# A change to a kernel

A Trainium2 kernel in raw Bass. Each change is traced through the code before it is run; then its result is given, and at the end why.

## The inputs

From the reference program:

~~~python
kernel_name = 'mk_conv_preact_d1_conv_nchw256_r4_664ca6'
_drawn_inputs = setup_inputs
def setup_inputs(seed: int=0):
    np.random.seed(seed)
    _w = jnp.asarray
    def _rec_inputs():
        import jax
        import jax.numpy as jnp
        _gk = jax.random.key(seed)
        x = -0.0003929 + 0.9999 * jax.random.normal(jax.random.fold_in(_gk, 1), (16, 64, 16, 16), jnp.float32)
        return x
    x = _rec_inputs()
    def _L0_conv_setup():
        import jax, jax.numpy as jnp
        import numpy as np
        HEADS = 8
        DIM_HEAD = 16
        DIM = 64
        HIDDEN = HEADS * DIM_HEAD
        EPS = 1e-05
        def group_norm(x, w, b, groups, eps=EPS):
            B, C, H, W = x.shape
            xg = x.reshape(B, groups, C // groups, H, W)
            mu = xg.mean(axis=(2, 3, 4), keepdims=True)
            var = xg.var(axis=(2, 3, 4), keepdims=True)
            xg = (xg - mu) * jax.lax.rsqrt(var + eps)
            x = xg.reshape(B, C, H, W)
            return x * w[None, :, None, None] + b[None, :, None, None]
        key = jax.random.key(seed)
        ks = jax.random.split(key, 4)
        B, H, W = (16, 16, 16)
        x = jax.random.normal(ks[0], (B, DIM, H, W), dtype=jnp.float32)
        qkv_w = jax.random.normal(ks[1], (3 * HIDDEN, DIM), dtype=jnp.float32) * 0.02
        qkv_b = jnp.zeros((3 * HIDDEN,), dtype=jnp.float32)
        out_w = jax.random.normal(ks[2], (DIM, HIDDEN), dtype=jnp.float32) * 0.02
        out_b = jnp.zeros((DIM,), dtype=jnp.float32)
        gn1_w = jnp.ones((DIM,), dtype=jnp.float32)
        gn1_b = jnp.zeros((DIM,), dtype=jnp.float32)
        gn2_w = jnp.ones((DIM,), dtype=jnp.float32)
        gn2_b = jnp.zeros((DIM,), dtype=jnp.float32)
        return {'x': x, 'gn1_w': gn1_w, 'gn1_b': gn1_b, 'qkv_w': qkv_w, 'qkv_b': qkv_b, 'out_w': out_w, 'out_b': out_b, 'gn2_w': gn2_w, 'gn2_b': gn2_b}
    _L0_conv_all = _L0_conv_setup()
    _L0_conv_in = {k: v for k, v in _L0_conv_all.items() if k in ('gn1_w', 'gn1_b', 'qkv_w', 'qkv_b', 'out_w', 'out_b', 'gn2_w', 'gn2_b')}
    del _L0_conv_all
    return {'x': x, 'L0_conv_gn1_w': _L0_conv_in['gn1_w'], 'L0_conv_gn1_b': _L0_conv_in['gn1_b'], 'L0_conv_qkv_w': _L0_conv_in['qkv_w'], 'L0_conv_qkv_b': _L0_conv_in['qkv_b'], 'L0_conv_out_w': _L0_conv_in['out_w'], 'L0_conv_out_b': _L0_conv_in['out_b'], 'L0_conv_gn2_w': _L0_conv_in['gn2_w'], 'L0_conv_gn2_b': _L0_conv_in['gn2_b']}
def setup_inputs(seed=0):
    import zlib
    import numpy as np
    out = dict(_drawn_inputs(seed))
    spreads = {'L0_conv_gn1_w': (1.0, 0.6),
     'L0_conv_gn1_b': (0.0, 0.507),
     'L0_conv_qkv_b': (0.0, 0.1),
     'L0_conv_out_b': (0.0, 0.1),
     'L0_conv_gn2_w': (1.0, 0.2),
     'L0_conv_gn2_b': (0.0, 0.1)}
    factors = {'L0_conv_qkv_w': 3.233}
    for name, (base, spread) in spreads.items():
        noise = np.random.default_rng([zlib.crc32(name.encode()), seed]).standard_normal(out[name].shape)
        drawn = base * np.exp(spread * noise) if base else spread * noise
        out[name] = jnp.asarray(drawn.astype(out[name].dtype))
    for name, factor in factors.items():
        out[name] = (out[name] * factor).astype(out[name].dtype)
    return out
~~~

## The kernel

This version passes the check below. Parts that the changes do not touch are left out, as marked.

~~~python
import numpy as np
import concourse.bass as bass
import concourse.mybir as mybir
from contextlib import ExitStack
F32 = mybir.dt.float32
F32R = mybir.dt.float32r
ALU = mybir.AluOpType
ACT = mybir.ActivationFunctionType
AX = mybir.AxisListType
IMAGES, CHANNELS, SIDE = 16, 64, 16
PIX = SIDE * SIDE
HEADS, DIM = 8, 16
HIDDEN = HEADS * DIM
PAIRS = IMAGES // 2
P = 2 * CHANNELS
CHUNKS = PIX // 128
BLOCKS = 2 * CHUNKS
GROUPS = 32
GROUP_CH = CHANNELS // GROUPS
EPS = 1e-5
QSCALE = DIM ** -0.5
LOADED = ((0, 1), (1, 2), (2, 4), (4, 8))
GROUPED = ((0, 1), (1, 2), (2, 4), (4, 8))
DMA = 16
GN1_W, GN1_B, OUT_B, GN2_W, GN2_B, LOW_ROW, PARAMS = range(7)
TILE = 64
TILES = HIDDEN // TILE
CENTER, AVG_IMAGE, MATRICES = slice(0, P), slice(P, 2 * P), 2 * P + TILE
HEAD_MASK = slice(2 * P, 2 * P + TILE)
Q, KV = slice(0, HIDDEN), slice(HIDDEN, 3 * HIDDEN)
FOLDS = CHANNELS + 1
IMAGE_SIZE = CHANNELS * PIX
EARLY = 2
SUMMED = ((2, 4), (6, 8))
WARM = (7, 5, 11, 2, 4)
def attention_kernel(nc, x, params, weights, b_qkv, matrices, out):
    ctx = ExitStack()
    with ctx:
        def sb(name, shape, dt=F32):
            return ctx.enter_context(nc.sbuf_tensor(name, shape, dt))
        def sem(name):
            return ctx.enter_context(nc.semaphore(name))
        def bank(name, shape):
            return ctx.enter_context(nc.psum_tensor(name, shape, F32))
        x_sb = sb("x_sb", [P, PAIRS, PIX])
# ... lines 46 to 49 left out
        w_f, wo_sb = w_all[:, 0:3 * HIDDEN], w_all[:, 3 * HIDDEN:]
        brow = sb("brow", [P, 3 * HIDDEN])
        bhigh = sb("bhigh", [P, 3 * HIDDEN], F32R)
        bsplit = sb("bsplit", [P, 3 * HIDDEN], F32R)
        ones = sb("ones", [P, 128], F32R)
        scales = sb("scales", [P, PIX], F32R)
# ... lines 56 to 64 left out
        pow_in = sb("pow_in", [P, 2, PAIRS])
        rstd = sb("rstd", [P, 2, PAIRS])
        minus_half = sb("minus_half", [P, PAIRS])
        coef_a = sb("coef_a", [P, PAIRS])
        mean_a = sb("mean_a", [P, PAIRS])
        coef_b = sb("coef_b", [P, PAIRS])
        coef_p = sb("coef_p", [P, PAIRS])
        mean_r = sb("mean_r", [P, PAIRS])
        rest0 = sb("rest0", [P, PAIRS])
        xn = sb("xn", [P, 2, PIX])
        kmx = sb("kmx", [128, BLOCKS * HEADS])
        ek = sb("ek", [128, 2, BLOCKS * HIDDEN])
        tree = sb("tree", [128, BLOCKS * HEADS, 8])
        tree2 = sb("tree2", [128, BLOCKS * HEADS, 4])
        tree3 = sb("tree3", [128, BLOCKS * HEADS, 2])
        ks = sb("ks", [128, 2, BLOCKS * HEADS])
        rks = sb("rks", [128, BLOCKS * HEADS])
        vs = sb("vs", [128, 2, BLOCKS * HIDDEN])
        nqmax = sb("nqmax", [HIDDEN, 2, 2])
        eq = sb("eq", [HIDDEN, 3, 2, PIX])
# ... lines 85 to 89 left out
        nb = sb("nb", [P, 2])
        oc = sb("oc", [P, 2, PIX])
        osq = sb("osq", [P, 2, PIX])
        ssq = sb("ssq", [P, 2])
        ve = sb("ve", [P, 2])
        orstd = sb("orstd", [P, 2])
        coef_o = sb("coef_o", [P, 2])
        skip = sb("skip", [P, PAIRS, PIX])
        res = sb("res", [P, PAIRS, PIX])
        kv_ps = [bank(f"kv_ps{u}", [128, 2, CHUNKS, 2, HEADS, DIM]) for u in range(2)]
        q_ps = bank("q_ps", [128, 2, 2, PIX])
        o_ps = [bank(f"o_ps{u}", [128, 512]) for u in range(2)]
        MEAN, VAR = PIX + 2 * TILE, PIX + 2 * TILE + 1
        AVG, OBC = 512 - 2 * PAIRS, 512 - 2 * PAIRS - 1
        gavg_banks = (o_ps[0], o_ps[1], o_ps[0], o_ps[1])
        x_in = [sem(f"x_in{n}") for n in range(len(LOADED))]
        par_in, mats_in, w_in, b_in = (sem(n) for n in ("par_in", "mats_in", "w_in", "b_in"))
        half_ready, b_zero, ones_ready, scales_ready = sem("half_ready"), sem("b_zero"), sem("ones_ready"), sem("scales_ready")
        w_ready, bhigh_ready, b_ready = sem("w_ready"), sem("bhigh_ready"), sem("b_ready")
# ... lines 109 to 111 left out
        xsum_ready, xmean_ready, xsq_ready, xvar_ready = (
            sem("xsum_ready"), sem("xmean_ready"), sem("xsq_ready"), sem("xvar_ready"))
        dev_ready, dev2_ready, gvar_ready = sem("dev_ready"), sem("dev2_ready"), sem("gvar_ready")
        mean_x_ready, scaled_ready = sem("mean_x_ready"), sem("scaled_ready")
        pow_ready, rstd_ready = sem("pow_ready"), sem("rstd_ready")
        pow0_ready, rstd0_ready, mean_r_ready = sem("pow0_ready"), sem("rstd0_ready"), sem("mean_r_ready")
        coef_ready, rest_ready = sem("coef_ready"), sem("rest_ready")
        late_mean_a_ready, late_coef_ready, coef_p_ready = (
            sem("late_mean_a_ready"), sem("late_coef_ready"), sem("coef_p_ready"))
        xn_ready = [sem(f"xn_ready{u}") for u in range(2)]
        kv_done = [sem(f"kv_done{n}") for n in range(2)]
        q_done = [sem(f"q_done{n}") for n in range(2)]
        kmax_ready, ksub_ready, kexp_ready = sem("kmax_ready"), sem("ksub_ready"), sem("kexp_ready")
        tree_step = sem("tree_step")
        ksum_ready, rks_ready, vs_ready = sem("ksum_ready"), sem("rks_ready"), sem("vs_ready")
        qmax_ready, qexp_ready, rq_ready = sem("qmax_ready"), sem("qexp_ready"), sem("rq_ready")
        ctx_done, ctxm_ready, fold_done, fold_ready = (
            sem("ctx_done"), sem("ctxm_ready"), sem("fold_done"), sem("fold_ready"))
        out_done, nb_ready = sem("out_done"), sem("nb_ready")
        ssq_ready, oc_ready, var_done = sem("ssq_ready"), sem("oc_ready"), sem("var_done")
        ve_ready, gn2_ready, coef_o_ready = sem("ve_ready"), sem("gn2_ready"), sem("coef_o_ready")
        skip_ready, res_ready = sem("skip_ready"), sem("res_ready")
        stored = sem("stored")
        def rows(image):
            return slice(image * CHANNELS, (image + 1) * CHANNELS)
        def folded(image):
            return slice(image * FOLDS, (image + 1) * FOLDS)
        def o_of(p):
            if p == PAIRS - 1:
                return kv_ps[(p - 1) % 2][:, 0, :, :, :, :].rearrange("p c t g d -> p (c t g d)")
            return o_ps[p % 2][:]
        def var_of(p):
            if p < PAIRS - 3:
                return o_of(p)[:, VAR:VAR + 1]
            if p < PAIRS - 1:
                return q_ps[:, p % 2, 1, 0:1]
            return kv_ps[p % 2][:, 0, 0, 0, 0, 0:1]
        def context_of(p):
            return o_of(p)[:, PIX:PIX + 2 * TILE].rearrange("p (i d) -> p i d", i=2)
        def there(p):
            return 0 <= p < PAIRS
        def wait(eng, semaphore, value):
            if value > 0:
                eng.wait_ge(semaphore, value)
        def group_of(p):
            return next(g for g, (a, b) in enumerate(GROUPED) if p < b)
        def load_of(p):
            return next(n for n, (a, b) in enumerate(LOADED) if p < b)
        def of(tensor, p):
            return tensor[:, p:p + 1]
        block = ctx.enter_context(nc.Block())
        @block.sync
        def _(sp):
            x_pair = x.rearrange("(p b) c n -> p (b c) n", b=2)
            o_pair = out.rearrange("(p b) c n -> p (b c) n", b=2)
            for n, (a, b) in enumerate(LOADED):
                sp.dma_start(x_sb[:, a:b, :], x_pair[a:b].rearrange("p c n -> c p n")).then_inc(x_in[n], DMA)
                if n == 1:
                    sp.dma_start(w_all[:, 0:3 * HIDDEN + CHANNELS], weights).then_inc(w_in, DMA)
            sp.dma_start(mats[:], matrices).then_inc(mats_in, DMA)
            for p in range(PAIRS):
                sp.wait_ge(res_ready, p + 1)
                sp.dma_start(o_pair[p], res[:, p, :]).then_inc(stored, DMA)
            sp.wait_ge(stored, DMA * PAIRS)
        @block.gpsimd
        def _(pool):
            nc.gpsimd.memset(ones[:].bitcast(F32), 1.0).then_inc(ones_ready, 1)
            nc.gpsimd.memset(minus_half[:], -0.5).then_inc(half_ready, 1)
            nc.gpsimd.memset(scales[:].bitcast(F32), QSCALE).then_inc(scales_ready, 1)
            def first_rstd(g):
                a, b = GROUPED[g]
                pool.wait_ge(pow_ready, g + 1)
                nc.gpsimd.tensor_tensor(rstd[:, 1, a:b], pow_in[:, 1, a:b], minus_half[:, a:b],
                                        ALU.pow).then_inc(rstd_ready, 1)
            def first_residual_rstd(a, b):
                pool.wait_ge(pow0_ready, group_of(b - 1) + 1)
                nc.gpsimd.tensor_tensor(rstd[:, 0, a:b], pow_in[:, 0, a:b], minus_half[:, a:b],
                                        ALU.pow).then_inc(rstd0_ready, 1)
            def group_rstd(g):
                a, b = GROUPED[g]
                pool.wait_ge(pow0_ready, g + 1)
                pool.wait_ge(pow_ready, g + 1)
                nc.gpsimd.tensor_tensor(rstd[:, :, a:b], pow_in[:, :, a:b],
                                        minus_half[:, a:b].unsqueeze(1).broadcast_to([P, 2, b - a]),
                                        ALU.pow).then_inc(rstd_ready, 1)
            def late_coefficients(g):
                a, b = GROUPED[g]
                pool.wait_ge(rstd_ready, g + 1)
                pool.wait_ge(scaled_ready, g + 1)
                pool.wait_ge(par_in, DMA)
                nc.gpsimd.tensor_tensor(mean_a[:, a:b], rstd[:, 1, a:b], scaled_mean[:, a:b],
                                        ALU.mult).then_inc(late_mean_a_ready, 1)
                nc.gpsimd.tensor_scalar(coef_a[:, a:b], rstd[:, 1, a:b], par[:, GN1_W:GN1_W + 1], None, ALU.mult)
                pool.wait_ge(late_mean_a_ready, g - 1)
                nc.gpsimd.tensor_scalar(coef_b[:, a:b], mean_a[:, a:b], par[:, GN1_B:GN1_B + 1], None,
                                        ALU.add).then_inc(late_coef_ready, 1)
            def residual_coefficients():
                pool.wait_ge(rstd0_ready, 2)
                pool.wait_ge(rstd_ready, len(GROUPED))
                pool.wait_ge(mean_x_ready, len(GROUPED))
                nc.gpsimd.tensor_tensor(mean_r[:], rstd[:, 0, :], minus_mean_x[:],
                                        ALU.mult).then_inc(mean_r_ready, 1)
                nc.gpsimd.tensor_scalar(coef_p[:], rstd[:, 0, :], 1.0, None, ALU.add).then_inc(coef_p_ready, 1)
                pool.wait_ge(mean_r_ready, 1)
                nc.gpsimd.tensor_scalar(rest0[:], mean_r[:], par[:, GN2_B:GN2_B + 1], None,
                                        ALU.add).then_inc(rest_ready, 1)
            def key_sums(p):
                r = p % 2
                pool.wait_ge(kexp_ready, p + 1)
                wait(pool, tree_step, 3 * p)
                e = ek[:, r, :].rearrange("p (g d) -> p g d", d=DIM)
                nc.gpsimd.tensor_tensor(tree[:], e[:, :, 0:8], e[:, :, 8:16], ALU.add).then_inc(tree_step, 1)
# ... lines 224 to 226 left out
                pool.wait_ge(tree_step, 3 * p + 2)
                wait(pool, ksum_ready, p)
                nc.gpsimd.tensor_tensor(tree3[:], tree2[:, :, 0:2], tree2[:, :, 2:4],
                                        ALU.add).then_inc(tree_step, 1)
                pool.wait_ge(tree_step, 3 * p + 3)
                wait(pool, rks_ready, p - 1)
                nc.gpsimd.tensor_tensor(ks[:, r, :], tree3[:, :, 0], tree3[:, :, 1],
                                        ALU.add).then_inc(ksum_ready, 1)
            def gn2_scale(p):
                if not there(p):
                    return
                r = p % 2
                pool.wait_ge(ve_ready, p + 1)
                wait(pool, coef_o_ready, p - 1)
                nc.gpsimd.tensor_tensor(orstd[:, r:r + 1], ve[:, r:r + 1], minus_half[:, 0:1],
                                        ALU.pow).then_inc(gn2_ready, 1)
            def residual(p):
                if not there(p):
                    return
                pool.wait_ge(coef_p_ready, 1)
                pool.wait_ge(rest_ready, 1)
                nc.gpsimd.tensor_scalar(skip[:, p, :], x_sb[:, p, :], of(coef_p, p), of(rest0, p),
                                        ALU.mult, ALU.add).then_inc(skip_ready, 1)
# ... lines 250 to 276 left out
        def _(act):
            act.dma_start(par_avg[:], params).then_inc(par_in, DMA)
            act.wait_ge(b_zero, 1)
            act.dma_start(brow[0:97:32, :], b_qkv).then_inc(b_in, DMA)
            act.preload_act_table(ACT.Exp)
            def bias_high():
                act.wait_ge(b_in, DMA)
                nc.scalar.activation(bhigh[:], brow[:], ACT.Copy).then_inc(bhigh_ready, 1)
            def scale_weights():
                act.wait_ge(w_in, DMA)
                nc.scalar.activation(w_f[:, Q], w_f[:, Q], ACT.Copy, scale=QSCALE).then_inc(w_ready, 1)
            def mean_weights():
                nc.scalar.activation(wjunk[:], wo_sb[:, 0:CHANNELS], ACT.Copy, scale=1.0 / IMAGE_SIZE,
                                     accum_out=wo_sb[:, CHANNELS:FOLDS]).then_inc(wsum_ready, 1)
            def raw_sums(n):
                a, b = SUMMED[n]
                act.wait_ge(x_in[load_of(a)], DMA)
                for p in range(a, b):
                    nc.scalar.activation(osq[:, p % 2, :], x_sb[:, p, :], ACT.Copy,
                                         accum_out=xsum[:, 0, p:p + 1]).then_inc(xsum_ready, 1)
                act.wait_ge(xsum_ready, 2 * n + 2)
                nc.scalar.activation(xmv[:, a:b, 0], xsum[:, 0, a:b], ACT.Copy,
                                     scale=1.0 / PIX).then_inc(xmean_ready, 1)
            def raw_squares(n):
                a, b = SUMMED[n]
                act.wait_ge(xmean_ready, n + 1)
                for p in range(a, b):
                    raw_square(p)
                raw_variances(n)
            def raw_square(p):
                nc.scalar.activation(oc[:, p % 2, :], x_sb[:, p, :], ACT.Square, bias=xmv[:, p, 0:1],
                                     scale=-1.0, accum_out=xsum[:, 1, p:p + 1]).then_inc(xsq_ready, 1)
            def raw_variances(n):
                a, b = SUMMED[n]
                act.wait_ge(xsq_ready, 2 * n + 2)
                nc.scalar.activation(xmv[:, a:b, 1], xsum[:, 1, a:b], ACT.Copy,
                                     scale=1.0 / PIX).then_inc(xvar_ready, 1)
            def affine(p):
                if not EARLY <= p < PAIRS:
                    return
                act.wait_ge(late_coef_ready, group_of(p) - 1)
                for image in range(2):
                    wait(act, kv_done[image], p - 1)
                    wait(act, q_done[image], p - 1)
                nc.scalar.activation(xn[:, p % 2, :], x_sb[:, p, :], ACT.Identity, bias=of(coef_b, p),
                                     scale=of(coef_a, p)).then_inc(xn_ready[p % 2], 1)
            def key_exp(p):
                if not there(p):
                    return
                r = p % 2
                act.wait_ge(ksub_ready, p + 1)
                nc.scalar.activation(ek[:, r, :], ek[:, r, :], ACT.Exp).then_inc(kexp_ready, 1)
            def query_exp(p):
                if not there(p):
                    return
                r = p % 2
                act.wait_ge(qmax_ready, p + 1)
                wait(act, out_done, p - 2)
                wait(act, rq_ready, p - 2)
                for image in range(2):
                    last = nc.scalar.activation(eq[:, p % 3, image, :], q_ps[:, image, 0, :], ACT.Exp,
                                                bias=nqmax[:, r, image:image + 1],
                                                accum_out=qs[:, p % 3, image:image + 1])
                last.then_inc(qexp_ready, 1)
            def fold_copy(p):
                if not there(p):
                    return
                r = p % 2
                act.wait_ge(fold_done, 2 * TILES * (p + 1))
                act.wait_ge(rq_ready, p + 1)
                wait(act, out_done, p - 1)
                for image in range(2):
                    last = nc.scalar.activation(fold[:, r, image, :], o_of(p)[:, folded(image)],
                                                ACT.Copy, scale=rq[:, r, image:image + 1])
                last.then_inc(fold_ready, 1)
            def squares(p):
                if not there(p):
                    return
                r = p % 2
                act.wait_ge(out_done, p + 1)
                act.wait_ge(nb_ready, p + 1)
                wait(act, var_done, p - 1)
                nc.scalar.activation(osq[:, r, :], o_of(p)[:, 0:PIX], ACT.Square, bias=of(nb, r),
                                     accum_out=of(ssq, r)).then_inc(ssq_ready, 1)
            def centred(p):
                if not there(p):
                    return
                r = p % 2
                wait(act, res_ready, p - 1)
                nc.scalar.activation(oc[:, r, :], o_of(p)[:, 0:PIX], ACT.Identity,
                                     bias=of(nb, r)).then_inc(oc_ready, 1)
            bias_high()
            scale_weights()
# ... lines 370 to 372 left out
            raw_sums(1)
            act.wait_ge(xmean_ready, 2)
            raw_square(6)
            key_exp(0)
# ... lines 377 to 402 left out
        def _(pe):
            def warm_up(count, to):
                for n in range(count):
                    nc.tensor.matmul(to, ones[:], ones[:].unsqueeze(1).broadcast_to([P, 4, 128]),
                                     start=True, stop=True, skip_group_check=True)
            def group_average(g):
                a, b = GROUPED[g]
                if g != 2:
                    pe.wait_ge(xmv_ready, min(g, 2) + 1)
                if g >= 2:
                    pe.wait_ge(xvar_ready, g - 1)
                    pe.wait_ge(pow_ready, g - 1)
                ins = nc.tensor.matmul(gavg_banks[g][:, AVG:AVG + 2 * (b - a)], avg_group,
                                       xmv[:, a:b, :], start=True, stop=True, skip_group_check=True)
                if g == 3:
                    pe.wait_ge(mats_in, DMA)
                    ins = nc.tensor.matmul(gavg_banks[g][:, OBC:OBC + 1], mats[:, CENTER],
                                           par[:, OUT_B:OUT_B + 1], start=True, stop=True,
                                           skip_group_check=True)
                ins.then_inc(gavg_done, 1)
            def bias(p):
                r = p % 2
                wait(pe, vs_ready, p - 1)
                pe.wait_ge(b_ready, 1)
                for image in range(2):
                    ins = nc.tensor.matmul(kv_ps[r][:, image, :, :, :, :], ones[rows(image), :],
                                           bsplit[rows(image), KV].unsqueeze(1).broadcast_to(
                                               [CHANNELS, CHUNKS, 2 * HIDDEN]),
                                           start=(p > 0), stop=(p == 0), skip_group_check=True)
                    if p == 0:
                        ins.then_inc(kv_done[image], 1)
            def keys_values(p):
                if not there(p):
                    return
                r = p % 2
                pe.wait_ge(xn_ready[r], p // 2 + 1)
                for chunk in range(CHUNKS):
                    for image in range(2):
                        ins = nc.tensor.matmul(kv_ps[r][:, image, chunk, :, :, :],
                                               xn[rows(image), r, chunk * 128:(chunk + 1) * 128],
                                               w_f[rows(image), KV], start=(p == 0 and chunk == 0),
                                               stop=(p > 0 and chunk == CHUNKS - 1), skip_group_check=True)
                        if p > 0 and chunk == CHUNKS - 1:
                            ins.then_inc(kv_done[image], 1)
            def queries(p):
                if not there(p):
                    return
                r = p % 2
                wait(pe, qexp_ready, p)
                pe.wait_ge(b_ready, 1)
                pe.wait_ge(w_ready, 1)
                pe.wait_ge(scales_ready, 1)
                for image in range(2):
                    nc.tensor.matmul(q_ps[:, image, 0, :], bsplit[rows(image), Q], scales[rows(image), 0:PIX],
                                     start=True, stop=False, skip_group_check=True)
                for image in range(2):
                    nc.tensor.matmul(q_ps[:, image, 0, :], w_f[rows(image), Q], xn[rows(image), r, :],
                                     start=False, stop=True, skip_group_check=True).then_inc(q_done[image], 1)
            def context(p):
                if not there(p):
                    return
                r = p % 2
                pe.wait_ge(vs_ready, p + 1)
                if p < PAIRS - 1:
                    wait(pe, ve_ready, p - 1)
                if p < 2:
                    pe.wait_ge(pow_ready, p + 3)
                if p == 1:
                    pe.wait_ge(obc_ready, 1)
                for image in range(2):
                    for chunk in range(CHUNKS):
                        for t in range(TILES):
                            part = slice(t * TILE, (t + 1) * TILE)
                            blk = (image * CHUNKS + chunk) * HIDDEN
                            cols = slice(blk + t * TILE, blk + (t + 1) * TILE)
                            ins = nc.tensor.matmul(context_of(p)[part, image, :], vs[:, r, cols], ek[:, r, cols],
                                                   start=(image == 0 and chunk == 0), stop=(chunk == CHUNKS - 1),
                                                   skip_group_check=True)
                            if image == 1 and chunk == CHUNKS - 1:
                                ins.then_inc(ctx_done, 1)
            def folds(p):
                if not there(p):
                    return
                pe.wait_ge(ctxm_ready, p + 1)
                wait(pe, wsum_ready, 1)
                for image in range(2):
                    for t in range(TILES):
                        part = slice(t * TILE, (t + 1) * TILE)
                        nc.tensor.matmul(o_of(p)[part, folded(image)], ctxm[part, p % 2, image, :], wo_sb[part, :],
                                         start=(image == 0), stop=True,
                                         skip_group_check=True).then_inc(fold_done, 1)
            def means(p):
                if not there(p):
                    return
                r = p % 2
                pe.wait_ge(fold_ready, p + 1)
                for image in range(2):
                    nc.tensor.matmul(o_of(p)[rows(image), MEAN:MEAN + 1],
                                           qs[:, p % 3, image:image + 1].broadcast_to([HIDDEN, CHANNELS]),
                                           fold[:, r, image, CHANNELS:FOLDS], start=True, stop=True,
                                           skip_group_check=True)
            def outputs(p):
                if not there(p):
                    return
                r = p % 2
                pe.wait_ge(fold_ready, p + 1)
                pe.wait_ge(qexp_ready, p + 1)
                for image in range(2):
                    ins = nc.tensor.matmul(o_of(p)[rows(image), 0:PIX], fold[:, r, image, 0:CHANNELS],
                                           eq[:, p % 3, image, :], start=True, stop=True, skip_group_check=True)
                ins.then_inc(out_done, 1)
            def variance(p):
                if not there(p):
                    return
                r = p % 2
                pe.wait_ge(ssq_ready, p + 1)
                if p < PAIRS - 3:
                    pe.wait_ge(oc_ready, p + 1)
                elif p < PAIRS - 1:
                    pe.wait_ge(qexp_ready, PAIRS)
                else:
                    pe.wait_ge(vs_ready, PAIRS)
                nc.tensor.matmul(var_of(p), mats[:, AVG_IMAGE], of(ssq, r),
                                 start=True, stop=True, skip_group_check=True).then_inc(var_done, 1)
            early = kv_ps[1][:, 0, :, :, :, :]
            pe.wait_ge(ones_ready, 1)
            warm_up(WARM[0], early)
            pe.wait_ge(par_in, DMA)
            group_average(0)
            group_average(1)
            warm_up(WARM[1], early)
            pe.wait_ge(w_in, DMA)
            keys_values(0)
            bias(0)
            group_average(2)
            bias(1)
            keys_values(1)
            queries(0)
            pe.wait_ge(pow_ready, 2)
            warm_up(WARM[2], o_ps[1][:])
            queries(1)
            bias(2)
            group_average(3)
            keys_values(2)
            context(0)
            for i in range(2, PAIRS - 1):
                folds(i - 2)
                queries(i)
                means(i - 2)
                outputs(i - 2)
                bias(i + 1)
                keys_values(i + 1)
                context(i - 1)
                variance(i - 2)
            folds(PAIRS - 3)
            queries(PAIRS - 1)
            pe.wait_ge(ve_ready, PAIRS - 3)
            warm_up(WARM[3], o_of(PAIRS - 2))
            context(PAIRS - 2)
            means(PAIRS - 3)
            outputs(PAIRS - 3)
            warm_up(WARM[4], kv_ps[0][:, 1, :, :, :, :])
            context(PAIRS - 1)
            folds(PAIRS - 2)
            variance(PAIRS - 3)
            folds(PAIRS - 1)
            means(PAIRS - 2)
            outputs(PAIRS - 2)
            means(PAIRS - 1)
            outputs(PAIRS - 1)
            variance(PAIRS - 2)
            variance(PAIRS - 1)
        @block.vector
        def _(dve):
            nc.vector.memset(brow[:], 0.0).then_inc(b_zero, 1)
            def raw_stats(p):
                dve.wait_ge(x_in[load_of(p)], DMA)
                nc.vector.bn_stats(xstat[:, p, :], x_sb[:, p, :]).then_inc(xstat_ready, 1)
            def channel_moments(p):
                dve.wait_ge(xstat_ready, p + 1 if p < 2 else p - 1)
                ins = nc.vector.bn_aggr(xmv[:, p, :], xstat[:, p, :])
                if p != 4:
                    ins.then_inc(xmv_ready, 1)
            def group_variance(g):
                a, b = GROUPED[g]
                avg = gavg_banks[g][:, AVG:AVG + 2 * (b - a)].rearrange("p (a t) -> p a t", t=2)
                dve.wait_ge(gavg_done, g + 1)
                if g >= 2:
                    dve.wait_ge(xvar_ready, g - 1)
                nc.vector.tensor_tensor(dev[:, a:b], xmv[:, a:b, 0], avg[:, :, 0],
                                        ALU.subtract).then_inc(dev_ready, 1)
                nc.vector.tensor_scalar(minus_mean_x[:, a:b], avg[:, :, 0], -1.0, None,
                                        ALU.mult).then_inc(mean_x_ready, 1)
                dve.wait_ge(dev_ready, g + 1)
                if b - a == 1:
                    nc.vector.tensor_scalar(gvar[:, a:b], dev[:, a:b], dev[:, a:b], avg[:, 0, 1:2], ALU.mult,
                                            ALU.add).then_inc(gvar_ready, 1)
                else:
                    nc.vector.tensor_tensor(dev2[:, a:b], dev[:, a:b], dev[:, a:b],
                                            ALU.mult).then_inc(dev2_ready, 1)
                    dve.wait_ge(dev2_ready, g - 1)
                    nc.vector.tensor_tensor(gvar[:, a:b], dev2[:, a:b], avg[:, :, 1],
                                            ALU.add).then_inc(gvar_ready, 1)
                dve.wait_ge(gvar_ready, g + 1)
                nc.vector.tensor_scalar(pow_in[:, 1, a:b], gvar[:, a:b], 1.0 + EPS, EPS * EPS,
                                        ALU.mult, ALU.add).then_inc(pow_ready, 1)
                nc.vector.tensor_scalar(pow_in[:, 0, a:b], gvar[:, a:b], EPS, None, ALU.add).then_inc(pow0_ready, 1)
                dve.wait_ge(mean_x_ready, g + 1)
                dve.wait_ge(par_in, DMA)
                nc.vector.tensor_scalar(scaled_mean[:, a:b], minus_mean_x[:, a:b], par[:, GN1_W:GN1_W + 1],
                                        None, ALU.mult).then_inc(scaled_ready, 1)
            def group_coefficients(g):
                a, b = GROUPED[g]
                dve.wait_ge(rstd_ready, g + 1)
                dve.wait_ge(scaled_ready, g + 1)
                nc.vector.tensor_scalar(coef_a[:, a:b], rstd[:, 1, a:b], par[:, GN1_W:GN1_W + 1], None, ALU.mult)
                nc.vector.tensor_scalar(coef_b[:, a:b], rstd[:, 1, a:b], scaled_mean[:, a:b],
                                        par[:, GN1_B:GN1_B + 1], ALU.mult, ALU.add).then_inc(coef_ready, 1)
            def affine(p):
                dve.wait_ge(coef_ready, group_of(p) + 1)
                nc.vector.tensor_scalar(xn[:, p, :], x_sb[:, p, :], of(coef_a, p), of(coef_b, p), ALU.mult,
                                        ALU.add).then_inc(xn_ready[p], 1)
            def prepare_bias():
                dve.wait_ge(bhigh_ready, 1)
                nc.vector.scalar_tensor_tensor(out=bsplit[:], in0=bhigh[:].bitcast(F32),
                                               scalar=par[:, LOW_ROW:LOW_ROW + 1], in1=brow[:],
                                               op0=ALU.mult, op1=ALU.add).then_inc(b_ready, 1)
            def spread(t):
                return t.rearrange("p (b g) -> p b g", b=BLOCKS).unsqueeze(3).broadcast_to(
                    [128, BLOCKS, HEADS, DIM])
            def per_head(t):
                return t.rearrange("p (b g d) -> p b g d", b=BLOCKS, g=HEADS)
            def half_of(p, n):
                return kv_ps[p % 2][:].rearrange("p i c t g d -> p (i c) t g d")[:, :, n, :, :]
            def key_max(p):
                if not there(p):
                    return
                for image in range(2):
                    dve.wait_ge(kv_done[image], p + 1)
                wait(dve, ksub_ready, p)
                nc.vector.tensor_reduce(kmx[:], half_of(p, 0), AX.X, ALU.max).then_inc(kmax_ready, 1)
            def key_shift(p):
                if not there(p):
                    return
                r = p % 2
                dve.wait_ge(kmax_ready, p + 1)
                wait(dve, ctx_done, TILES * (p - 1))
                nc.vector.tensor_tensor(per_head(ek[:, r, :]), half_of(p, 0), spread(kmx[:]),
                                        ALU.subtract).then_inc(ksub_ready, 1)
            def query_max(p):
                if not there(p):
                    return
                for image in range(2):
                    dve.wait_ge(q_done[image], p + 1)
                wait(dve, qexp_ready, p - 1)
                nc.vector.tensor_reduce(nqmax[:, p % 2, :], q_ps[:, :, 0, :], AX.X, ALU.max,
                                        negate=True).then_inc(qmax_ready, 1)
            def key_norm(p):
                if not there(p):
                    return
                dve.wait_ge(ksum_ready, p + 1)
                wait(dve, vs_ready, p)
                nc.vector.reciprocal(rks[:], ks[:, p % 2, :]).then_inc(rks_ready, 1)
            def last_key_sums():
                p = PAIRS - 1
                dve.wait_ge(kexp_ready, p + 1)
                dve.wait_ge(rks_ready, p - 1)
                nc.vector.tensor_reduce(ks[:, p % 2, :], ek[:, p % 2, :].rearrange("p (g d) -> p g d", d=DIM),
                                        AX.X, ALU.add).then_inc(ksum_ready, 1)
            def scale_values(p):
                if not there(p):
                    return
                r = p % 2
                dve.wait_ge(rks_ready, p + 1)
                wait(dve, ctx_done, TILES * (p - 1))
                nc.vector.tensor_tensor(per_head(vs[:, r, :]), half_of(p, 1), spread(rks[:]),
                                        ALU.mult).then_inc(vs_ready, 1)
            def query_norm(p):
                if not there(p):
                    return
                r = p % 2
                dve.wait_ge(qexp_ready, p + 1)
                wait(dve, fold_ready, p - 1)
                nc.vector.reciprocal(rq[:, r, :], qs[:, p % 3, :]).then_inc(rq_ready, 1)
            def mask_context(p):
                if not there(p):
                    return
                r = p % 2
                if p == 0:
                    dve.wait_ge(mats_in, DMA)
                dve.wait_ge(ctx_done, TILES * (p + 1))
                wait(dve, fold_done, 2 * TILES * (p - 1))
                nc.vector.tensor_tensor(ctxm[:, p % 2, :, :], context_of(p),
                                        mats[:, HEAD_MASK].unsqueeze(1).broadcast_to([P, 2, TILE]),
                                        ALU.mult).then_inc(ctxm_ready, 1)
            def output_bias():
                dve.wait_ge(gavg_done, 4)
                nc.vector.tensor_copy(obc[:], gavg_banks[3][:, OBC:OBC + 1]).then_inc(obc_ready, 1)
            def minus_mean(p):
                if not there(p):
                    return
                r = p % 2
                wait(dve, obc_ready, 1)
                dve.wait_ge(out_done, p + 1)
                wait(dve, oc_ready, p - 1)
                nc.vector.tensor_tensor(of(nb, r), obc[:], o_of(p)[:, MEAN:MEAN + 1],
                                        ALU.subtract).then_inc(nb_ready, 1)
            def variance_eps(p):
                if not there(p):
                    return
                r = p % 2
                dve.wait_ge(var_done, p + 1)
                wait(dve, gn2_ready, p - 1)
                nc.vector.tensor_scalar(of(ve, r), var_of(p), 1.0 / PIX, EPS, ALU.mult,
                                        ALU.add).then_inc(ve_ready, 1)
            def output_scale(p):
                if not there(p):
                    return
                r = p % 2
                dve.wait_ge(gn2_ready, p + 1)
                nc.vector.tensor_scalar(of(coef_o, r), of(orstd, r), par[:, GN2_W:GN2_W + 1], None,
                                        ALU.mult).then_inc(coef_o_ready, 1)
            def finish(p):
                if not there(p):
                    return
                r = p % 2
                dve.wait_ge(coef_o_ready, p + 1)
                dve.wait_ge(skip_ready, p + 1)
                dve.wait_ge(oc_ready, p + 1)
                nc.vector.scalar_tensor_tensor(out=res[:, p, :], in0=oc[:, r, :], scalar=of(coef_o, r),
                                               in1=skip[:, p, :], op0=ALU.mult,
                                               op1=ALU.add).then_inc(res_ready, 1)
# ... lines 735 to 739 left out
            group_variance(1)
            group_coefficients(0)
            affine(0)
            prepare_bias()
            group_coefficients(1)
            affine(1)
            raw_stats(4)
            key_max(0)
            key_shift(0)
            key_max(1)
            key_shift(1)
            query_max(0)
            group_variance(2)
            key_norm(0)
            scale_values(0)
            raw_stats(5)
            channel_moments(4)
            channel_moments(5)
            query_max(1)
            group_variance(3)
            output_bias()
# ... lines 761 to 801 left out
def kernel(**inputs):
# ... lines 803 to 810 left out
    image = (c[:, None] // CHANNELS == c[None, :] // CHANNELS) / CHANNELS
# ... lines 812 to 821 left out
    args = [nc.dram_tensor(n + "_dram", a.shape, mybir.dt.from_np(a.dtype), kind="ExternalInput").ap()
            for n, a in data.items()]
    out = nc.dram_tensor("out_dram", (IMAGES, CHANNELS, PIX), F32, kind="ExternalOutput").ap()
# ... lines 825 to 828 left out
~~~

## The check

Each version is built for the chip and then run in the instruction-level simulator with its race detector on. The run must end, and the outputs must be finite and agree with the reference within bounds. A version can fail by a data race, a semaphore race, a deadlock, NaN or inf, wrong values, a read of memory that it has not written, or a refusal by the build. The simulator fills memory that was never written with NaN and refuses most reads of bytes that still belong to an earlier tile.

## Change 1, to the kernel above

~~~diff
--- before.py
+++ after.py
@@ -27,7 +27,7 @@
 TILES = HIDDEN // TILE
 CENTER, AVG_IMAGE, MATRICES = slice(0, P), slice(P, 2 * P), 2 * P + TILE
 HEAD_MASK = slice(2 * P, 2 * P + TILE)
-Q, KV = slice(0, HIDDEN), slice(HIDDEN, 3 * HIDDEN)
+Q, K, V = (slice(n * HIDDEN, (n + 1) * HIDDEN) for n in range(3))
 FOLDS = CHANNELS + 1
 IMAGE_SIZE = CHANNELS * PIX
 EARLY = 2
@@ -71,7 +71,7 @@
         coef_p = sb("coef_p", [P, PAIRS])
         mean_r = sb("mean_r", [P, PAIRS])
         rest0 = sb("rest0", [P, PAIRS])
-        xn = sb("xn", [P, 2, PIX])
+        xn = sb("xn", [P, 3, PIX])
         kmx = sb("kmx", [128, BLOCKS * HEADS])
         ek = sb("ek", [128, 2, BLOCKS * HIDDEN])
         tree = sb("tree", [128, BLOCKS * HEADS, 8])
@@ -96,7 +96,8 @@
         coef_o = sb("coef_o", [P, 2])
         skip = sb("skip", [P, PAIRS, PIX])
         res = sb("res", [P, PAIRS, PIX])
-        kv_ps = [bank(f"kv_ps{u}", [128, 2, CHUNKS, 2, HEADS, DIM]) for u in range(2)]
+        k_ps = bank("k_ps", [128, 2, 2, CHUNKS, HIDDEN])
+        v_ps = bank("v_ps", [128, 2, 2, CHUNKS, HIDDEN])
         q_ps = bank("q_ps", [128, 2, 2, PIX])
         o_ps = [bank(f"o_ps{u}", [128, 512]) for u in range(2)]
         MEAN, VAR = PIX + 2 * TILE, PIX + 2 * TILE + 1
@@ -118,8 +119,9 @@
         coef_ready, rest_ready = sem("coef_ready"), sem("rest_ready")
         late_mean_a_ready, late_coef_ready, coef_p_ready = (
             sem("late_mean_a_ready"), sem("late_coef_ready"), sem("coef_p_ready"))
-        xn_ready = [sem(f"xn_ready{u}") for u in range(2)]
-        kv_done = [sem(f"kv_done{n}") for n in range(2)]
+        xn_ready = [sem(f"xn_ready{u}") for u in range(3)]
+        k_done = [sem(f"k_done{n}") for n in range(2)]
+        v_done = [sem(f"v_done{n}") for n in range(2)]
         q_done = [sem(f"q_done{n}") for n in range(2)]
         kmax_ready, ksub_ready, kexp_ready = sem("kmax_ready"), sem("ksub_ready"), sem("kexp_ready")
         tree_step = sem("tree_step")
@@ -138,14 +140,14 @@
             return slice(image * FOLDS, (image + 1) * FOLDS)
         def o_of(p):
             if p == PAIRS - 1:
-                return kv_ps[(p - 1) % 2][:, 0, :, :, :, :].rearrange("p c t g d -> p (c t g d)")
+                return k_ps[:, 0, :, :, :].rearrange("p u c d -> p (u c d)")
             return o_ps[p % 2][:]
         def var_of(p):
             if p < PAIRS - 3:
                 return o_of(p)[:, VAR:VAR + 1]
             if p < PAIRS - 1:
                 return q_ps[:, p % 2, 1, 0:1]
-            return kv_ps[p % 2][:, 0, 0, 0, 0, 0:1]
+            return k_ps[:, 1, 0, 0, 0:1]
         def context_of(p):
             return o_of(p)[:, PIX:PIX + 2 * TILE].rearrange("p (i d) -> p i d", i=2)
         def there(p):
@@ -316,10 +318,10 @@
                     return
                 act.wait_ge(late_coef_ready, group_of(p) - 1)
                 for image in range(2):
-                    wait(act, kv_done[image], p - 1)
-                    wait(act, q_done[image], p - 1)
-                nc.scalar.activation(xn[:, p % 2, :], x_sb[:, p, :], ACT.Identity, bias=of(coef_b, p),
-                                     scale=of(coef_a, p)).then_inc(xn_ready[p % 2], 1)
+                    wait(act, v_done[image], p - 2)
+                    wait(act, q_done[image], p - 2)
+                nc.scalar.activation(xn[:, p % 3, :], x_sb[:, p, :], ACT.Identity, bias=of(coef_b, p),
+                                     scale=of(coef_a, p)).then_inc(xn_ready[p % 3], 1)
             def key_exp(p):
                 if not there(p):
                     return
@@ -420,30 +422,42 @@
                                            par[:, OUT_B:OUT_B + 1], start=True, stop=True,
                                            skip_group_check=True)
                 ins.then_inc(gavg_done, 1)
-            def bias(p):
-                r = p % 2
-                wait(pe, vs_ready, p - 1)
+            def add_bias(p, to, part, done):
                 pe.wait_ge(b_ready, 1)
                 for image in range(2):
-                    ins = nc.tensor.matmul(kv_ps[r][:, image, :, :, :, :], ones[rows(image), :],
-                                           bsplit[rows(image), KV].unsqueeze(1).broadcast_to(
-                                               [CHANNELS, CHUNKS, 2 * HIDDEN]),
+                    ins = nc.tensor.matmul(to[:, image, 0, :, :], ones[rows(image), :],
+                                           bsplit[rows(image), part].unsqueeze(1).broadcast_to(
+                                               [CHANNELS, CHUNKS, HIDDEN]),
                                            start=(p > 0), stop=(p == 0), skip_group_check=True)
                     if p == 0:
-                        ins.then_inc(kv_done[image], 1)
-            def keys_values(p):
-                if not there(p):
-                    return
-                r = p % 2
-                pe.wait_ge(xn_ready[r], p // 2 + 1)
+                        ins.then_inc(done[image], 1)
+            def project(p, to, part, done):
                 for chunk in range(CHUNKS):
                     for image in range(2):
-                        ins = nc.tensor.matmul(kv_ps[r][:, image, chunk, :, :, :],
-                                               xn[rows(image), r, chunk * 128:(chunk + 1) * 128],
-                                               w_f[rows(image), KV], start=(p == 0 and chunk == 0),
+                        ins = nc.tensor.matmul(to[:, image, 0, chunk, :],
+                                               xn[rows(image), p % 3, chunk * 128:(chunk + 1) * 128],
+                                               w_f[rows(image), part], start=(p == 0 and chunk == 0),
                                                stop=(p > 0 and chunk == CHUNKS - 1), skip_group_check=True)
                         if p > 0 and chunk == CHUNKS - 1:
-                            ins.then_inc(kv_done[image], 1)
+                            ins.then_inc(done[image], 1)
+            def keys(p):
+                wait(pe, ksub_ready, p)
+                if p > 0:
+                    add_bias(p, k_ps, K, k_done)
+                pe.wait_ge(xn_ready[p % 3], p // 3 + 1)
+                project(p, k_ps, K, k_done)
+                if p == 0:
+                    add_bias(p, k_ps, K, k_done)
+            def values(p):
+                if not there(p):
+                    return
+                wait(pe, vs_ready, p)
+                if p > 0:
+                    add_bias(p, v_ps, V, v_done)
+                pe.wait_ge(xn_ready[p % 3], p // 3 + 1)
+                project(p, v_ps, V, v_done)
+                if p == 0:
+                    add_bias(p, v_ps, V, v_done)
             def queries(p):
                 if not there(p):
                     return
@@ -456,7 +470,7 @@
                     nc.tensor.matmul(q_ps[:, image, 0, :], bsplit[rows(image), Q], scales[rows(image), 0:PIX],
                                      start=True, stop=False, skip_group_check=True)
                 for image in range(2):
-                    nc.tensor.matmul(q_ps[:, image, 0, :], w_f[rows(image), Q], xn[rows(image), r, :],
+                    nc.tensor.matmul(q_ps[:, image, 0, :], w_f[rows(image), Q], xn[rows(image), p % 3, :],
                                      start=False, stop=True, skip_group_check=True).then_inc(q_done[image], 1)
             def context(p):
                 if not there(p):
@@ -524,7 +538,7 @@
                     pe.wait_ge(vs_ready, PAIRS)
                 nc.tensor.matmul(var_of(p), mats[:, AVG_IMAGE], of(ssq, r),
                                  start=True, stop=True, skip_group_check=True).then_inc(var_done, 1)
-            early = kv_ps[1][:, 0, :, :, :, :]
+            early = q_ps[:, 1, :, :]
             pe.wait_ge(ones_ready, 1)
             warm_up(WARM[0], early)
             pe.wait_ge(par_in, DMA)
@@ -532,36 +546,36 @@
             group_average(1)
             warm_up(WARM[1], early)
             pe.wait_ge(w_in, DMA)
-            keys_values(0)
-            bias(0)
+            keys(0)
+            values(0)
+            queries(0)
             group_average(2)
-            bias(1)
-            keys_values(1)
-            queries(0)
+            keys(1)
             pe.wait_ge(pow_ready, 2)
             warm_up(WARM[2], o_ps[1][:])
             queries(1)
-            bias(2)
+            keys(2)
             group_average(3)
-            keys_values(2)
             context(0)
+            values(1)
             for i in range(2, PAIRS - 1):
                 folds(i - 2)
                 queries(i)
                 means(i - 2)
                 outputs(i - 2)
-                bias(i + 1)
-                keys_values(i + 1)
+                keys(i + 1)
                 context(i - 1)
+                values(i)
                 variance(i - 2)
             folds(PAIRS - 3)
             queries(PAIRS - 1)
             pe.wait_ge(ve_ready, PAIRS - 3)
             warm_up(WARM[3], o_of(PAIRS - 2))
             context(PAIRS - 2)
+            values(PAIRS - 1)
             means(PAIRS - 3)
             outputs(PAIRS - 3)
-            warm_up(WARM[4], kv_ps[0][:, 1, :, :, :, :])
+            warm_up(WARM[4], k_ps[:, 1, :, :, :].rearrange("p u c d -> p (u c) d"))
             context(PAIRS - 1)
             folds(PAIRS - 2)
             variance(PAIRS - 3)
@@ -628,26 +642,27 @@
                                                scalar=par[:, LOW_ROW:LOW_ROW + 1], in1=brow[:],
                                                op0=ALU.mult, op1=ALU.add).then_inc(b_ready, 1)
             def spread(t):
-                return t.rearrange("p (b g) -> p b g", b=BLOCKS).unsqueeze(3).broadcast_to(
-                    [128, BLOCKS, HEADS, DIM])
+                return t.rearrange("p (i b) -> p i b", i=2).unsqueeze(3).broadcast_to(
+                    [128, 2, CHUNKS * HEADS, DIM])
             def per_head(t):
-                return t.rearrange("p (b g d) -> p b g d", b=BLOCKS, g=HEADS)
-            def half_of(p, n):
-                return kv_ps[p % 2][:].rearrange("p i c t g d -> p (i c) t g d")[:, :, n, :, :]
+                return t.rearrange("p (i b d) -> p i b d", i=2, d=DIM)
+            def parts_of(t):
+                return t[:, :, 0, :, :].rearrange("p i c (g d) -> p i (c g) d", d=DIM)
             def key_max(p):
                 if not there(p):
                     return
                 for image in range(2):
-                    dve.wait_ge(kv_done[image], p + 1)
+                    dve.wait_ge(k_done[image], p + 1)
                 wait(dve, ksub_ready, p)
-                nc.vector.tensor_reduce(kmx[:], half_of(p, 0), AX.X, ALU.max).then_inc(kmax_ready, 1)
+                nc.vector.tensor_reduce(kmx[:].rearrange("p (i b) -> p i b", i=2), parts_of(k_ps), AX.X,
+                                        ALU.max).then_inc(kmax_ready, 1)
             def key_shift(p):
                 if not there(p):
                     return
                 r = p % 2
                 dve.wait_ge(kmax_ready, p + 1)
                 wait(dve, ctx_done, TILES * (p - 1))
-                nc.vector.tensor_tensor(per_head(ek[:, r, :]), half_of(p, 0), spread(kmx[:]),
+                nc.vector.tensor_tensor(per_head(ek[:, r, :]), parts_of(k_ps), spread(kmx[:]),
                                         ALU.subtract).then_inc(ksub_ready, 1)
             def query_max(p):
                 if not there(p):
@@ -674,8 +689,10 @@
                     return
                 r = p % 2
                 dve.wait_ge(rks_ready, p + 1)
+                for image in range(2):
+                    dve.wait_ge(v_done[image], p + 1)
                 wait(dve, ctx_done, TILES * (p - 1))
-                nc.vector.tensor_tensor(per_head(vs[:, r, :]), half_of(p, 1), spread(rks[:]),
+                nc.vector.tensor_tensor(per_head(vs[:, r, :]), parts_of(v_ps), spread(rks[:]),
                                         ALU.mult).then_inc(vs_ready, 1)
             def query_norm(p):
                 if not there(p):
@@ -746,9 +763,9 @@
             raw_stats(4)
             key_max(0)
             key_shift(0)
+            query_max(0)
             key_max(1)
             key_shift(1)
-            query_max(0)
             group_variance(2)
             key_norm(0)
             scale_values(0)
~~~

### Trace

1. Hunks in order.
   - `Q, KV` becomes `Q, K, V`, three 128-column slices.
   - `xn` goes from 2 to 3 slots.
   - `kv_ps[0..1]` become `k_ps` and `v_ps`, each `[128, 2, 2, CHUNKS, HIDDEN]`.
   - `xn_ready` gets 3 entries; `kv_done` splits into `k_done` and `v_done`.
   - `o_of(7)` and `var_of(7)` move into `k_ps`.
   - ACT `affine` uses slot `p % 3` and waits for `p - 2`.
   - `bias`/`keys_values` become `add_bias`, `project`, `keys`, `values`; `queries` reads `xn[..., p % 3, :]`.
   - `early` moves to `q_ps[:, 1]`; the PE order changes; WARM[4] goes to `k_ps[:, 1]`.
   - DVE views are rewritten, `scale_values` gains a `v_done` wait, and `query_max(0)` moves ahead of `key_max(1)`.

2. PSUM space. `k_ps` is 2*2*2*128 = 1024 fp32, 4 KiB, two banks with the image as the bank index. `v_ps` takes two, `q_ps` two, `o_ps` two: eight, which is all there are. Index `u = 0` covers columns 0..255; `u = 1` is filler until `o_of(7)`, which spans all 512 columns of image 0's bank. `xn` grows by 1 KiB per partition, too little to need a sum.

3. Are the new views right? `parts_of(k_ps)` takes `[:, :, 0]`, giving [128,2,2,128], then [128,2,16,16]. Chunk stride 128 equals 8 heads times 16, so `(c g)` merges. `kmx` viewed as [128,2,16] has index image*16 + chunk*8 + head, matching `spread`. `per_head(ek)` maps 512 columns to [2,16,16], the same offset as `blk = (image * CHUNKS + chunk) * HIDDEN` in `context`. Each subtract or multiply has one PSUM input, the legal number for VectorE. Shapes close.

4. Accumulation bits. For `p == 0`, chunk 0 with `start` clears the image's bank and writes columns 0..127. Chunk 1 without `start` finds clear bits and overwrites 128..255. The bias then adds over all 256. For `p > 0`, the bias has `start=True` over 256 columns, and both chunks add. The Trainium skill's page on PSUM says that `first_mm` clears the whole bank on the written quadrants; each image owns its bank, so neither image disturbs the other, and keys no longer share a bank with values.

5. Completion counts. At p=0 the bias matmul gives each `k_done[image]` one increment; at p=3 the chunk-1 projection does. Thus pair p brings the count to p+1, matching `key_max` and `scale_values`.

6. Can PE overwrite keys still being read? `keys(p)` waits for `ksub_ready >= p`: keys(1) needs 1, keys(4) needs 4, keys(7) needs 7. `key_shift(p-1)` is the last reader and itself waits for `kmax_ready`, so both readers are done. `values(p)` waits for `vs_ready >= p`, whose increment is the only reader of `v_ps`. Closed.

7. Third `xn` slot. ACT `affine(3)` overwrites slot 0 after `v_done >= 1` and `q_done >= 1`; `affine(5)` needs 3 and 3, so pair 2 is finished; `affine(7)` needs 5 and 5, so pair 4 is finished. The slot's former user is p-3 each time. `keys(p-3)` has no separate wait, but precedes `values(p-3)` on PE, and the TensorE page has matmuls complete in program order. `xn_ready[0]` is raised for pairs 0, 3, 6 and awaited at 1, 2, 3; slot 1 for 1, 4, 7; slot 2 for 2, 5. The next increment of a slot follows `v_done`, hence follows the previous wait. `queries(p)` has no `xn_ready` wait, but `keys(p)` always precedes it on PE, for example keys(2) before queries(2).

8. Does the prologue cycle? PE runs keys(0), values(0), queries(0), group_average(2), keys(1). DVE runs key_max(0), key_shift(0), query_max(0), key_max(1). query_max(0) needs only queries(0), already ahead of keys(1); keys(1) needs `ksub_ready` 1, ahead of query_max(0). The DVE move therefore closes. queries(1) needs `qexp_ready` 1, which needs qmax(0). keys(2) needs key_shift(1) and affine(2); group_variance(2) needs gavg_done 3, issued before keys(1). group_average(3) now follows keys(2), but affine(2) needs only group 2's coefficients. No printed cycle; part of the ACT and Pool order is left out.

9. Middle trip, i=4. PE issues folds(2), queries(4), outputs(2), keys(5), context(3), values(4). keys(5) needs key_shift(4), whose k_ps input was written by keys(4) one trip earlier and whose `ctx_done` of 6 comes from context(2), also earlier. scale_values(4) needs values(4), behind context(3), which needs scale_values(3). The chain descends. A cycle would close, for example, if DVE put a result of context(3), values(4) or variance(2) before key_shift(4); the DVE loop is left out, while the printed prologue has key_shift(1) ahead of scale_values(0).

10. Early warm-up into `q_ps[:, 1]`: it is before queries(0) on PE, and no DVE or ACT read precedes `q_done`. queries(0) restarts the bank. Its 512 outputs match the 4x128 moving operand. Closed.

11. Tail reuse. context(7) writes `k_ps[:, 0]` after `vs_ready >= 8`, which descends from key_exp(7) and `ksub_ready` 8, so pair 7's keys are dead. `var_of(7)` waits for the same count. The remaining question is `warm_up(WARM[4], k_ps[:, 1, ...])`: it overwrites image 1 of pair 7's keys before context(7)'s wait. No explicit `ksub_ready >= 8` stands in front. A related wait ahead of it is `vs_ready >= 7` in context(6) and values(7). If DVE issues key_shift(7) before scale_values(6), as the prologue does with 1 and 0, that count covers the read, the Vector queue being FIFO and its op draining before the next starts. The deciding lines are left out, so this place stays conditional.

12. Tail progress: values(7) follows context(6); context(7) needs scale_values(7), which needs `v_done` 8, already issued ahead of it. The final `var_of(5)` and `var_of(6)` places in `q_ps` keep their `qexp_ready` wait. No loop appears.

13. Weighing. Layout, bits, counts and slot reuse all close on printed lines. The riskiest access is the WARM[4] write over `k_ps[:, 1]`; `pe.wait_ge(vs_ready, p + 1)` in context(6) closes it, given the DVE order shown in the prologue. A data race there would be the first suspicion to come true, ahead of a hang from hidden order. The forecast is a pass.

Verdict before the run: it passes the check (chance of passing: 77 in 100).

### Result

The version passed the check.

## Why change 1 passed

A near version failed with a data race:

~~~text
PsumBankConflict: PSUM bank conflict (core 0): DVE READ(k_ps) and the earlier PE WRITE(k_ps) both use PSUM bank 0, partitions 0-31, and nothing orders them: the earlier instruction is PE instruction #32 and engine DVE is only synchronized with PE instructions through #20.
Prior Instruction I-479 :  PE Matmult out=[dt.float32@k_ps_set+384:[[1024, 128], [1, 128]]] in=[dt.float32@w_all_set+128:[[449, 64], [1, 128]], dt.float32@xn_set+384:[[512, 64], [1, 128]]] start_tensor_calc=False stop_tensor_calc=True tile_size=(64, 128) tile_position=(0, 0)  update:S[k_done0]++1
[cut]
~~~

From that version to this one (the hunks that bear on the fault; 13 others are left out):

~~~diff
--- before.py
+++ after.py
@@ -426,5 +426,5 @@
                 pe.wait_ge(b_ready, 1)
                 for image in range(2):
-                    ins = nc.tensor.matmul(to[:, image, p % 2, :, :], ones[rows(image), :],
+                    ins = nc.tensor.matmul(to[:, image, 0, :, :], ones[rows(image), :],
                                            bsplit[rows(image), part].unsqueeze(1).broadcast_to(
                                                [CHANNELS, CHUNKS, HIDDEN]),
@@ -433,9 +433,8 @@
                         ins.then_inc(done[image], 1)
             def project(p, to, part, done):
-                r = p % 2
                 for chunk in range(CHUNKS):
                     for image in range(2):
-                        ins = nc.tensor.matmul(to[:, image, r, chunk, :],
-                                               xn[rows(image), r, chunk * 128:(chunk + 1) * 128],
+                        ins = nc.tensor.matmul(to[:, image, 0, chunk, :],
+                                               xn[rows(image), p % 3, chunk * 128:(chunk + 1) * 128],
                                                w_f[rows(image), part], start=(p == 0 and chunk == 0),
                                                stop=(p > 0 and chunk == CHUNKS - 1), skip_group_check=True)
@@ -443,16 +442,18 @@
                             ins.then_inc(done[image], 1)
             def keys(p):
-                wait(pe, ksub_ready, p - 1)
+                wait(pe, ksub_ready, p)
                 if p > 0:
                     add_bias(p, k_ps, K, k_done)
-                pe.wait_ge(xn_ready[p % 2], p // 2 + 1)
+                pe.wait_ge(xn_ready[p % 3], p // 3 + 1)
                 project(p, k_ps, K, k_done)
                 if p == 0:
                     add_bias(p, k_ps, K, k_done)
             def values(p):
-                wait(pe, vs_ready, p - 1)
+                if not there(p):
+                    return
+                wait(pe, vs_ready, p)
                 if p > 0:
                     add_bias(p, v_ps, V, v_done)
-                pe.wait_ge(xn_ready[p % 2], p // 2 + 1)
+                pe.wait_ge(xn_ready[p % 3], p // 3 + 1)
                 project(p, v_ps, V, v_done)
                 if p == 0:
@@ -646,6 +647,6 @@
             def per_head(t):
                 return t.rearrange("p (i b d) -> p i b d", i=2, d=DIM)
-            def parts_of(t, p):
-                return t[:, :, p % 2, :, :].rearrange("p i c (g d) -> p i (c g) d", d=DIM)
+            def parts_of(t):
+                return t[:, :, 0, :, :].rearrange("p i c (g d) -> p i (c g) d", d=DIM)
             def key_max(p):
                 if not there(p):
@@ -654,5 +655,5 @@
                     dve.wait_ge(k_done[image], p + 1)
                 wait(dve, ksub_ready, p)
-                nc.vector.tensor_reduce(kmx[:].rearrange("p (i b) -> p i b", i=2), parts_of(k_ps, p), AX.X,
+                nc.vector.tensor_reduce(kmx[:].rearrange("p (i b) -> p i b", i=2), parts_of(k_ps), AX.X,
                                         ALU.max).then_inc(kmax_ready, 1)
             def key_shift(p):
@@ -662,5 +663,5 @@
                 dve.wait_ge(kmax_ready, p + 1)
                 wait(dve, ctx_done, TILES * (p - 1))
-                nc.vector.tensor_tensor(per_head(ek[:, r, :]), parts_of(k_ps, p), spread(kmx[:]),
+                nc.vector.tensor_tensor(per_head(ek[:, r, :]), parts_of(k_ps), spread(kmx[:]),
                                         ALU.subtract).then_inc(ksub_ready, 1)
             def query_max(p):
~~~

The easiest place to break is PE rewriting keys while DVE still reads that bank. `k_ps` puts each image in one 2 KiB bank, so pairs p and p-1 meet there.

The closing line is `wait(pe, ksub_ready, p)` in `keys(p)`. keys(1) needs count 1, given by key_shift(0), which itself waits for key_max(0).

The near version alternated halves with `to[:, image, r, chunk, :]` and waited `wait(pe, ksub_ready, p - 1)`. For keys(1) that value is 0, so no wait was issued. The blamed write, `k_ps_set+384` from `xn_set+384`, is half 1, chunk 1, image 0: the last image-0 matmul of an odd pair's keys, and the early PE count #32 points to keys(1). The DVE read is not named; likely key_max(0) or key_shift(0), reading half 0. The columns are disjoint but the bank is one.

The message states the deciding rule for bank 0, partitions 0-31: two engines there must be ordered. The Trainium skill's PSUM page agrees, counting by bank × quadrant and saying that disjoint columns collide too.

Before change 1, `kv_ps` gave each parity its own banks, so the looser `wait(pe, vs_ready, p - 1)` was safe. Values get the same cure from `wait(pe, vs_ready, p)`.

On a chip. No chip run of this version is shown, and a pass in the simulator leaves that open.

The trace in hindsight. The forecast was right. Step 6 decided it: `ksub_ready >= p` puts both key readers before the next pair's keys are written to the bank. It argued by overwritten keys; the bank rule makes the same wait necessary even for disjoint halves.

Step 11's "its op draining before the next starts" is too strong: the Trainium skill's VectorE page says a next op that is not held starts earlier. The strict FIFO queue is the firmer ground.

Step 11 rightly left the WARM[4] write conditional on the hidden DVE order; step 13's closure of it borrowed that order from the prologue; steps 8 and 9 also met left-out order. The pass settles these doubts for the simulator's check only. The recounted numbers in steps 2, 5, 7 and 9 hold.

To carry over. When a double buffer in PSUM is folded into one bank, check that the writer waits for the last reader of the immediately preceding use: disjoint columns of one bank × quadrant do not separate two engines.
